# A change to a kernel

A Trainium2 kernel in Tile. Each change is traced through the code before it is run; then its result is given, and at the end why.

## The kernel

This version passes the check below. Lines that stand in the diff are not repeated here, as marked.

~~~python
from contextlib import ExitStack
import concourse.bass as bass
import concourse.tile as tile
from concourse import mybir
# ... lines 5 to 10 stand in the diff
PSUM = bass.MemoryType.PSUM
def merge(*lists):
    order = [
        ((i + 0.5) / len(steps), n, i) for n, steps in enumerate(lists) for i in range(len(steps))
    ]
    for _, n, i in sorted(order):
        lists[n][i]()
@with_exitstack
def kernel_body(
    ctx: ExitStack,
    tc: tile.TileContext,
    x: bass.AP,
    ctxT: bass.AP,
    mask: bass.AP,
    g_xattn: bass.AP,
    g_ffn: bass.AP,
    wq: bass.AP,
    wk: bass.AP,
    wv: bass.AP,
    wo: bass.AP,
    routerT: bass.AP,
    gate_w: bass.AP,
    gate_bT: bass.AP,
    up_w: bass.AP,
    up_bT: bass.AP,
    down_w: bass.AP,
    down_b: bass.AP,
    out: bass.AP,
):
    nc = tc.nc
    B, N, D = x.shape
    C, M = ctxT.shape[1], ctxT.shape[2]
    H, HD = 16, 16
    E, _, F = gate_w.shape
    KD = D // 128
    C1 = C - 128
    NG = H // 4
    R_MAX, R_MASK = HD, HD + 1
# ... lines 49 to 54 stand in the diff
    EPS = 1e-5
    BIG = 1e30
# ... lines 57 to 80 stand in the diff
    nc.gpsimd.memset(mhalf, -0.5)
    gates = const.tile([128, 2], F32)
    nc.sync.dma_start(out=gates[:, 0:1], in_=g_xattn.partition_broadcast(128))
    nc.sync.dma_start(out=gates[:, 1:2], in_=g_ffn.partition_broadcast(128))
    tg = const.tile([128, 2], F32)
# ... lines 86 to 101 stand in the diff
        mv = small.tile([N, nc.vector.BN_AGGR_DIM], F32, name="mv", tag="mv")
        nc.vector.bn_aggr(mv, stats)
        ve = small.tile([N, 1], F32, name="ve", tag="ve")
        nc.vector.tensor_scalar_add(ve, mv[:, 1:2], EPS)
        rstd = small.tile([N, 1], F32, name="rstd", tag="rstd")
        nc.gpsimd.tensor_tensor(rstd, ve, mhalf[:N], ALU.pow)
# ... lines 108 to 132 stand in the diff
        load_ctx(0)
        wv0 = ac.tile([128, D], F32)
        nc.sync.dma_start(out=wv0, in_=wv[0:128])
        wv1 = ac.tile([C1 + 1, D], F32)
        nc.gpsimd.memset(wv1[C1 : C1 + 1], 0.0)
        nc.sync.dma_start(out=wv1[0:C1], in_=wv[128:C])
        wop = ac.tile([128, NG, D], F32)
        nc.gpsimd.memset(wop, 0.0)
        for r in range(4):
            nc.sync.dma_start(
# ... lines 143 to 152 stand in the diff
            wqp[:, :, 0:HD], stage_q.rearrange("p k (h d) -> p (k h) d", d=HD)
        )
        wk0 = ac.tile([128, H, 32], F32)
        nc.gpsimd.memset(wk0, 0.0)
        nc.gpsimd.tensor_copy(
            wk0[:, :, 0:HD], stage_k[:, 0, :].rearrange("p (h d) -> p h d", d=HD)
        )
        wk1 = ac.tile([C1 + 1, H, 32], F32)
        nc.gpsimd.memset(wk1, 0.0)
        nc.gpsimd.tensor_copy(
            wk1[:C1, :, 0:HD], stage_k[:C1, 1, :].rearrange("p (h d) -> p h d", d=HD)
        )
        nc.gpsimd.memset(wk1[C1 : C1 + 1, :, R_MASK : R_MASK + 1], 1.0)
        id4 = ident.rearrange("p (r d) -> p r d", d=32)
        row_max = ac.tile([128, 1], F32)
        nc.vector.reduce_sum(row_max, id4[:, :, R_MAX], axis=AX.X)
        row_mask = ac.tile([128, 1], F32)
        nc.vector.reduce_sum(row_mask, id4[:, :, R_MASK], axis=AX.X)
        spread = ac.tile([128, 4, 32], F32)
        nc.vector.tensor_copy(
            spread, id4[:, :, R_MAX : R_MAX + 1].to_broadcast([128, 4, 32])
        )
        valid = ac.tile([B, 1], F32)
        nc.vector.reduce_max(valid, mu, axis=AX.X)
        valid_b = ac.tile([B, 128], F32)
        nc.vector.tensor_copy(valid_b, valid.to_broadcast([B, 128]))
        vps = ps_m.tile([128, 512], F32, name="vps", tag="m")
        nc.tensor.transpose(vps[:, :B], valid_b, ident[:B, :B])
        q_scale = ac.tile([128, B], F32)
# ... lines 182 to 193 stand in the diff
                xns[b] = a2.tile([N, D], F32, name=f"xn_{b}", tag="xn")
                layernorm(xs[b // GB][:, b % GB, :], xns[b])
            return run
        def before(b):
            s = st[b] = {}
            steps = []
            vt, mt = v_sb[b % 2], m_sb[b % 2]
# ... lines 201 to 206 stand in the diff
                    nc.tensor.transpose(
                        ps[:, k * N : (k + 1) * N],
                        xns[b][:, k * 128 : (k + 1) * 128],
                        ident[:N, :N],
                    )
                s["xnT"] = a2.tile([128, KD, N], F32, name=f"xnT_{b}", tag="xnT")
                nc.scalar.copy(s["xnT"].rearrange("p k n -> p (k n)"), ps[:, : KD * N])
            def qproj():
                ps = ps_m.tile([128, 512], F32, name=f"q_{b}", tag="m")
                for g in range(NG):
                    for k in range(KD):
                        nc.tensor.matmul(
                            ps[:, g * N : (g + 1) * N],
                            lhsT=wqp[:, k * H + 4 * g : k * H + 4 * g + 4, :],
                            rhs=s["xnT"][:, k, :],
                            start=(k == 0),
                            stop=(k == KD - 1),
                        )
                s["q1"] = a2.tile([128, NG * N], F32, name=f"q1_{b}", tag="q1")
                nc.vector.tensor_scalar(
                    s["q1"],
                    ps[:, : NG * N],
                    q_scale[:, b : b + 1],
                    q_bias[:, b : b + 1],
                    ALU.mult,
                    ALU.add,
                )
            def kproj(g):
                def run():
                    c0, c1 = ctx_tiles[b]
                    if g == 0:
                        s["k"] = a2.tile([128, NG, M], F32, name=f"k_{b}", tag="k")
                    ps = ps_m.tile([128, 512], F32, name=f"kp_{b}_{g}", tag="m")
                    for k, (w, c) in enumerate(((wk0, c0), (wk1, c1))):
                        nc.tensor.matmul(
                            ps[:, :M],
                            lhsT=w[:, 4 * g : 4 * g + 4, :],
                            rhs=c,
                            start=(k == 0),
                            stop=(k == 1),
                        )
                    nc.scalar.activation(s["k"][:, g, :], ps[:, :M], AF.Identity, bias=row_max)
                return run
            def vproj(c):
                def run():
                    c0, c1 = ctx_tiles[b]
                    ps = ps_m.tile([128, 512], F32, name=f"vp_{b}_{c}", tag="m")
                    for k, (w, t) in enumerate(((wv0, c0), (wv1, c1))):
                        nc.tensor.matmul(
                            ps[:KC, :D],
                            lhsT=t[:, c * KC : (c + 1) * KC],
                            rhs=w,
                            start=(k == 0),
                            stop=(k == 1),
                        )
                    nc.scalar.copy(
                        vt[:, c, :, 0:HD], ps[:KC, :D].rearrange("p (h d) -> p h d", d=HD)
                    )
                return run
            def row_maxima(g, r):
                def run():
                    ps = ps_s.tile([128, 512], F32, name=f"s_{b}_{g}_{r}", tag="s")
                    rows = slice(32 * r, 32 * r + 32)
                    nc.tensor.matmul(
                        ps[:N, :M],
                        lhsT=s["q1"][rows, g * N : (g + 1) * N],
                        rhs=s["k"][rows, g, :],
                        start=True,
                        stop=True,
                    )
                    nc.vector.reduce_max(
                        mt[:, g, r, R_MAX : R_MAX + 1], ps[:N, :M], axis=AX.X
                    )
                return run
            def q_less_max():
                ps = ps_m.tile([128, 512], F32, name=f"mt_{b}", tag="m")
                for g in range(NG):
                    nc.tensor.transpose(
                        ps[:, g * N : (g + 1) * N],
                        mt[:, g, :, :].rearrange("p r d -> p (r d)"),
                        ident[:N, :N],
                    )
                s["q2"] = a2.tile([128, NG * N], F32, name=f"q2_{b}", tag="q2")
                nc.vector.tensor_tensor(s["q2"], s["q1"], ps[:, : NG * N], ALU.subtract)
            steps += [load, xt, qproj]
            for g in range(NG):
                steps.append(kproj(g))
                if g < NKC:
                    steps.append(vproj(g))
                steps += [row_maxima(g, r) for r in range(4)]
                if g == 1 and b + 1 < B:
                    steps.append(norm(b + 1))
            steps.append(q_less_max)
            return steps
        def after(b):
            s = st[b]
            steps = []
            vt = v_sb[b % 2]
            pts = {}
            def scores(rp, c):
# ... lines 307 to 317 stand in the diff
                            rows = slice(32 * r, 32 * r + 32)
                            nc.tensor.matmul(
                                pss[r][:KC, g * N : (g + 1) * N],
                                lhsT=s["k"][rows, g, c * KC : (c + 1) * KC],
                                rhs=s["q2"][rows, g * N : (g + 1) * N],
                                start=True,
# ... lines 324 to 351 stand in the diff
            s = st[b]
            blk, bi = b // GB, b % GB
            xb = xs[blk][:, bi, :]
            def normalise():
                dps = ps_m.tile([128, 512], F32, name=f"d_{b}", tag="m")
                nc.tensor.matmul(
                    dps[:, : NG * N],
                    lhsT=spread.rearrange("p r d -> p (r d)"),
                    rhs=s["osb"],
# ... lines 361 to 369 stand in the diff
                for g in range(NG):
                    nc.tensor.matmul(
                        ps[:N, :D],
                        lhsT=s["on"][:, g * N : (g + 1) * N],
                        rhs=wop[:, g, :],
                        start=(g == 0),
                        stop=(g == NG - 1),
                    )
                nc.vector.scalar_tensor_tensor(
# ... lines 379 to 410 stand in the diff
                nc.vector.reduce_max(mx, lg, axis=AX.X)
                ex = small.tile([N, GB, E], F32, name="ex", tag="ex")
                nc.vector.tensor_tensor(ex, lg, wide(mx), ALU.subtract)
                nc.scalar.activation(ex, ex, AF.Exp)
                sm = small.tile([N, GB], F32, name="sm", tag="sm")
                nc.vector.reduce_sum(sm, ex, axis=AX.X)
                nc.vector.reciprocal(sm, sm)
                pr = small.tile([N, GB, E], F32, name="pr", tag="pr")
                nc.vector.tensor_tensor(pr, ex, wide(sm), ALU.mult)
                full = [N, GB, E, E]
                others = pr.unsqueeze(2).to_broadcast(full)
                own = pr.unsqueeze(3).to_broadcast(full)
                eq = small.tile(full, F32, name="eq", tag="eq", bufs=2)
                nc.vector.tensor_tensor(eq, others, own, ALU.is_equal)
                nc.vector.tensor_tensor(
                    eq, eq, tri.unsqueeze(1).to_broadcast(full), ALU.mult
                )
                gt = small.tile(full, F32, name="gt", tag="gt", bufs=2)
                nc.vector.tensor_tensor(gt, others, own, ALU.is_gt)
                nc.vector.tensor_tensor(gt, gt, eq, ALU.add)
                rank = small.tile([N, GB, E], F32, name="rank", tag="rank")
                nc.vector.reduce_sum(rank, gt, axis=AX.X)
                top = small.tile([N, GB, E], F32, name="top", tag="top")
                nc.vector.scalar_tensor_tensor(top, rank, 1.5, pr, ALU.is_lt, ALU.mult)
                tot = small.tile([N, GB], F32, name="tot", tag="tot")
# ... lines 436 to 453 stand in the diff
                    nc.tensor.matmul(
                        pb[:N, :D],
                        lhsT=pT[:, i * N : (i + 1) * N],
                        rhs=db,
# ... lines 458 to 464 stand in the diff
            return steps
        norm(0)()
        for b in range(-1, B + 1):
            merge(
                before(b + 1) if b + 1 < B else [],
# ... lines 470 to 539 stand in the diff
    from concourse.bass_utils import run_bass_kernel_spmd
    def bias_rows(a):
        e, f = a.shape
        return a.reshape(e * f // 128, 128).T
    a = {k: np.asarray(v) for k, v in inputs.items()}
    given = {
        "x": a["x"],
        "ctxT": a["ctx_768"].transpose(0, 2, 1),
        "mask": a["mask_BxS2_bf1"].view(np.uint8),
        "g_xattn": a["g_xattn"],
        "g_ffn": a["g_ffn"],
        "wq": a["L0_xattn_Wq"],
        "wk": a["L0_xattn_Wk"],
        "wv": a["L0_xattn_Wv"],
        "wo": a["L0_xattn_Wo"],
        "routerT": a["L0_ffn_router_w"].T,
        "gate_w": a["L0_ffn_gate_w"],
        "gate_bT": bias_rows(a["L0_ffn_gate_b"]),
        "up_w": a["L0_ffn_up_w"],
        "up_bT": bias_rows(a["L0_ffn_up_b"]),
        "down_w": a["L0_ffn_down_w"],
        "down_b": a["L0_ffn_down_b"],
    }
    nc = bacc.Bacc("TRN2", target_bir_lowering=False, num_devices=1)
    arrays, args = {}, []
    for name, v in given.items():
        v = np.ascontiguousarray(v)
        arrays[f"in_{name}_dram"] = v
        args.append(
            nc.dram_tensor(
                f"in_{name}_dram", v.shape, mybir.dt.from_np(v.dtype), kind="ExternalInput"
            ).ap()
        )
    args.append(nc.dram_tensor("out_dram", a["x"].shape, F32, kind="ExternalOutput").ap())
    with tile.TileContext(nc) as tc:
        kernel_body(tc, *args)
    r = run_bass_kernel_spmd(nc, [arrays], core_ids=[0])
    return r.results[0]["out_dram"]
~~~

## The check

Each version is built for the chip and then run in the instruction-level simulator with its race detector on. The run must end, and the outputs must be finite and agree with the reference within bounds. A version can fail by a data race, a semaphore race, a deadlock, NaN or inf, wrong values, a read of memory that it has not written, or a refusal by the build. The simulator fills memory that was never written with NaN and refuses most reads of bytes that still belong to an earlier tile. Tile gives a tile its slot at its first write; tiles of one tag take their slots in the order in which the code first writes them, while other ready work may be reordered; a deadlock over slots is found when the kernel is built.

## Change 1, to the kernel above

~~~diff
--- before.py
+++ after.py
@@ -5,6 +5,7 @@
 from concourse.masks import make_identity
 from concourse._compat import with_exitstack
 F32 = mybir.dt.float32
+I32 = mybir.dt.int32
 AF = mybir.ActivationFunctionType
 ALU = mybir.AluOpType
 AX = mybir.AxisListType
@@ -49,6 +50,13 @@
     KC = 125
     NKC = M // KC
     NF = F // 128
+    T = B * N
+    TOP = 2
+    BLK = 128
+    CAP = T
+    NBLK = TOP * T // BLK + E - 1
+    BMAX = CAP // BLK
+    W = D + 4
     GB = 4
     NB = B // GB
     TB = GB * N
@@ -57,24 +65,25 @@
     const = ctx.enter_context(tc.tile_pool(name="const", bufs=1))
     xp = ctx.enter_context(tc.tile_pool(name="xp", bufs=1))
     small = ctx.enter_context(tc.tile_pool(name="small", bufs=4))
-    wpool = ctx.enter_context(tc.tile_pool(name="w", bufs=3))
-    xs = [xp.tile([N, GB, D], F32, name=f"xs{i}", tag=f"xs{i}") for i in range(NB)]
-    xn2T = [xp.tile([128, KD, TB], F32, name=f"xn2T{i}", tag=f"xn2T{i}") for i in range(NB)]
-    probs = [xp.tile([N, GB, E], F32, name=f"probs{i}", tag=f"probs{i}") for i in range(NB)]
-    acc = [xp.tile([N, GB, D], F32, name=f"acc{i}", tag=f"acc{i}") for i in range(NB)]
+    wpool = ctx.enter_context(tc.tile_pool(name="w", bufs=1))
+    dram = ctx.enter_context(tc.tile_pool(name="dram", bufs=1, space=bass.MemoryType.DRAM))
+    xs = {}
     def load_x(i):
+        xs[i] = xp.tile([N, GB, D], F32, name=f"xs{i}", tag="xs", bufs=2)
         nc.sync.dma_start(
             out=xs[i], in_=x[i * GB : (i + 1) * GB].rearrange("b p d -> p b d")
         )
+    routed = dram.tile([E * CAP, W], F32, name="routed", tag="routed")
+    total = dram.tile([T + BLK, D], F32, name="total", tag="total")
+    bias_d = dram.tile([E, 2, F], F32, name="bias_d", tag="bias_d")
     load_x(0)
+    wg = wpool.tile([128, E, KD, F], F32, name="wg", tag="wg")
+    wu = wpool.tile([128, E, KD, F], F32, name="wu", tag="wu")
+    wd = wpool.tile([128, E, NF, D], F32, name="wd", tag="wd")
     def load_w(e):
-        wg = wpool.tile([128, KD, F], F32, name=f"wg{e}", tag="wg")
-        nc.sync.dma_start(out=wg, in_=gate_w[e].rearrange("(k p) f -> p k f", p=128))
-        wu = wpool.tile([128, KD, F], F32, name=f"wu{e}", tag="wu")
-        nc.sync.dma_start(out=wu, in_=up_w[e].rearrange("(k p) f -> p k f", p=128))
-        wd = wpool.tile([128, NF, D], F32, name=f"wd{e}", tag="wd")
-        nc.sync.dma_start(out=wd, in_=down_w[e].rearrange("(k p) d -> p k d", p=128))
-        return wg, wu, wd
+        nc.sync.dma_start(out=wg[:, e], in_=gate_w[e].rearrange("(k p) f -> p k f", p=128))
+        nc.sync.dma_start(out=wu[:, e], in_=up_w[e].rearrange("(k p) f -> p k f", p=128))
+        nc.sync.dma_start(out=wd[:, e], in_=down_w[e].rearrange("(k p) d -> p k d", p=128))
     ident = const.tile([128, 128], F32)
     make_identity(nc, ident)
     mhalf = const.tile([128, 1], F32)
@@ -86,16 +95,39 @@
     nc.scalar.activation(tg, gates, AF.Tanh)
     rwT = const.tile([128, KD, E], F32)
     nc.sync.dma_start(out=rwT, in_=routerT.rearrange("(k p) e -> p k e", p=128))
-    gb = const.tile([128, E * NF], F32)
-    nc.sync.dma_start(out=gb, in_=gate_bT)
-    ub = const.tile([128, E * NF], F32)
-    nc.sync.dma_start(out=ub, in_=up_bT)
     db = const.tile([E, D], F32)
     nc.sync.dma_start(out=db, in_=down_b)
     tri = const.tile([N, E, E], F32)
     nc.gpsimd.memset(tri, 0.0)
     for e in range(1, E):
         nc.gpsimd.memset(tri[:, e, 0:e], 1.0)
+    ones = const.tile([128, 128], F32)
+    nc.gpsimd.memset(ones, 1.0)
+    ahead = const.tile([N, N], F32)
+    nc.gpsimd.affine_select(
+        out=ahead, in_=ones[:N, :N], compare_op=ALU.is_gt, fill=0.0, base=0,
+        pattern=[[1, N]], channel_multiplier=-1,
+    )
+    region = const.tile([N, GB, E], F32)
+    for e in range(E):
+        nc.gpsimd.memset(region[:, :, e : e + 1], float(e * CAP))
+    number_i = const.tile([N, B], I32)
+    nc.gpsimd.iota(number_i, pattern=[[N, B]], base=0, channel_multiplier=1)
+    number = const.tile([N, B], F32)
+    nc.gpsimd.tensor_copy(number, number_i)
+    lane_i = const.tile([128, 1], I32)
+    nc.gpsimd.iota(lane_i, pattern=[[0, 1]], base=0, channel_multiplier=1)
+    lane = const.tile([128, 1], F32)
+    nc.gpsimd.tensor_copy(lane, lane_i)
+    index_i = const.tile([128, NBLK], I32)
+    nc.gpsimd.iota(index_i, pattern=[[1, NBLK]], base=0, channel_multiplier=0)
+    index = const.tile([128, NBLK], F32)
+    nc.gpsimd.tensor_copy(index, index_i)
+    routed_n = const.tile([N, E], F32)
+    nc.gpsimd.memset(routed_n, 0.0)
+    clear = const.tile([128, D], F32)
+    nc.gpsimd.memset(clear, 0.0)
+    nc.gpsimd.dma_start(out=total[T : T + BLK], in_=clear)
     def layernorm(src, dst):
         stats = small.tile([N, nc.vector.BN_STATS_DIM], F32, name="stats", tag="stats")
         nc.vector.bn_stats(stats, src)
@@ -108,25 +140,28 @@
         nc.vector.tensor_scalar(dst, src, mv[:, 0:1], rstd, ALU.subtract, ALU.mult)
     with tc.tile_pool(name="aconst", bufs=1) as ac, tc.tile_pool(
         name="a2", bufs=2
-    ) as a2, tc.tile_pool(name="pt", bufs=6) as ptp, tc.tile_pool(
+    ) as a2, tc.tile_pool(name="pt", bufs=3) as ptp, tc.tile_pool(
         name="ps_s", bufs=2, space=PSUM
     ) as ps_s, tc.tile_pool(name="ps_t", bufs=3, space=PSUM) as ps_t, tc.tile_pool(
         name="ps_m", bufs=2, space=PSUM
     ) as ps_m, tc.tile_pool(name="ps_o", bufs=1, space=PSUM) as ps_o:
-        stage_q = a2.tile([128, KD, D], F32, name="stage_q", tag="stage")
+        stage_q = a2.tile([128, KD, D], F32, name="stage_q", tag="k")
         nc.sync.dma_start(out=stage_q, in_=wq.rearrange("(k p) d -> p k d", p=128))
-        stage_k = a2.tile([128, KD, D], F32, name="stage_k", tag="stage")
+        stage_k = a2.tile([128, KD, D], F32, name="stage_k", tag="k")
         nc.sync.dma_start(out=stage_k[:, 0, :], in_=wk[0:128])
         nc.sync.dma_start(out=stage_k[:C1, 1, :], in_=wk[128:C])
+        stage_b = a2.tile([128, 2, E * NF], F32, name="stage_b", tag="stage_b", bufs=1)
+        nc.sync.dma_start(out=stage_b[:, 0, :], in_=gate_bT)
+        nc.sync.dma_start(out=stage_b[:, 1, :], in_=up_bT)
         ctx_tiles = {}
         mu = ac.tile([B, M], mybir.dt.uint8)
         nc.sync.dma_start(out=mu, in_=mask)
         mb = ac.tile([B, M], F32)
         nc.vector.tensor_scalar(mb, mu, 1.0, BIG, ALU.subtract, ALU.mult)
         def load_ctx(b):
-            c0 = a2.tile([128, M], F32, name=f"c0_{b}", tag="c0", bufs=3)
+            c0 = a2.tile([128, M], F32, name=f"c0_{b}", tag="c0", bufs=2)
             nc.sync.dma_start(out=c0, in_=ctxT[b, 0:128])
-            c1 = a2.tile([C1 + 1, M], F32, name=f"c1_{b}", tag="c1", bufs=3)
+            c1 = a2.tile([C1 + 1, M], F32, name=f"c1_{b}", tag="c1", bufs=2)
             nc.sync.dma_start(out=c1[0:C1], in_=ctxT[b, 128:C])
             nc.sync.dma_start(out=c1[C1 : C1 + 1], in_=mb[b : b + 1])
             ctx_tiles[b] = (c0, c1)
@@ -143,10 +178,8 @@
                 out=wop[32 * r : 32 * r + HD],
                 in_=wo.rearrange("(g r d) n -> r d g n", r=4, d=HD)[r],
             )
-        for i in range(1, NB):
-            load_x(i)
+        load_x(1)
         load_ctx(1)
-        ws = [load_w(e) for e in range(2)]
         wqp = ac.tile([128, KD * H, 32], F32)
         nc.gpsimd.memset(wqp, 0.0)
         nc.gpsimd.tensor_copy(
@@ -182,12 +215,21 @@
         nc.vector.tensor_scalar_mul(q_scale, vps[:, :B], HD**-0.5)
         q_bias = ac.tile([128, B], F32)
         nc.vector.tensor_scalar_mul(q_bias, vps[:, :B], row_mask)
+        for i in range(2):
+            bps = ps_m.tile([128, 512], F32, name=f"bps{i}", tag="m")
+            nc.tensor.transpose(bps[: E * NF, :128], stage_b[:, i, :], ident)
+            bsb = a2.tile([E * NF, 128], F32, name=f"bsb{i}", tag="bsb", bufs=1)
+            nc.vector.tensor_copy(bsb, bps[: E * NF, :128])
+            nc.sync.dma_start(
+                out=bias_d[:, i, :].rearrange("e (k p) -> e k p", p=128), in_=bsb
+            )
         v_sb = [ac.tile([KC, NKC, H, 32], F32, name=f"v{i}", tag=f"v{i}") for i in range(2)]
         m_sb = [ac.tile([N, NG, 4, 32], F32, name=f"m{i}", tag=f"m{i}") for i in range(2)]
         for i in range(2):
             nc.gpsimd.memset(v_sb[i], 1.0)
             nc.gpsimd.memset(m_sb[i], 0.0)
         st = {}
+        rows, lgs = {}, {}
         xns = {}
         def norm(b):
             def run():
@@ -201,6 +243,10 @@
             def load():
                 if b + 2 < B:
                     load_ctx(b + 2)
+                if b % GB == 0 and 0 < b // GB < NB - 1:
+                    load_x(b // GB + 1)
+                if b % 2 == 0:
+                    load_w(b // 2)
             def xt():
                 ps = ps_m.tile([128, 512], F32, name=f"xt_{b}", tag="m")
                 for k in range(KD):
@@ -307,11 +353,8 @@
                 def run():
                     rs = (2 * rp, 2 * rp + 1)
                     pss = {}
+                    pts[rp, c] = ptp.tile([KC, 2, NG * N], F32, name=f"pt_{b}_{rp}_{c}", tag="pt")
                     for r in rs:
-                        if c == 0:
-                            pts[r] = ptp.tile(
-                                [KC, NKC, NG * N], F32, name=f"pt_{b}_{r}", tag="pt"
-                            )
                         pss[r] = ps_t.tile([128, 512], F32, name=f"st_{b}_{r}_{c}", tag="st")
                     for g in range(NG):
                         for r in rs:
@@ -324,28 +367,30 @@
                                 stop=True,
                             )
                     for r in rs:
-                        nc.scalar.activation(pts[r][:, c, :], pss[r][:KC, : NG * N], AF.Exp)
+                        nc.scalar.activation(pts[rp, c][:, r % 2, :], pss[r][:KC, : NG * N], AF.Exp)
                 return run
-            def values(g):
+            def values(rp, c):
                 def run():
-                    if g == 0:
+                    if rp == 0 and c == 0:
                         s["o"] = ps_o.tile([128, 512], F32, name=f"o_{b}", tag="o")
-                    for c in range(NKC):
-                        for r in range(4):
+                    for g in range(NG):
+                        for r in (2 * rp, 2 * rp + 1):
                             nc.tensor.matmul(
                                 s["o"][32 * r : 32 * r + 32, g * N : (g + 1) * N],
                                 lhsT=vt[:, c, 4 * g + r, :],
-                                rhs=pts[r][:, c, g * N : (g + 1) * N],
-                                start=(c == 0),
+                                rhs=pts[rp, c][:, r % 2, g * N : (g + 1) * N],
+                                start=(c == 0 and g == 0),
                                 stop=(c == NKC - 1),
                                 skip_group_check=True,
                             )
                 return run
             def evacuate():
-                s["osb"] = a2.tile([128, NG * N], F32, name=f"osb_{b}", tag="osb")
+                s["osb"] = a2.tile([128, NG * N], F32, name=f"osb_{b}", tag="osb", bufs=1)
                 nc.scalar.copy(s["osb"], s["o"][:, : NG * N])
-            steps += [scores(rp, c) for rp in range(2) for c in range(NKC)]
-            steps += [values(g) for g in range(NG)]
+            steps += [scores(0, c) for c in range(NKC)]
+            for c in range(NKC):
+                steps += [scores(1, c), values(0, c)]
+            steps += [values(1, c) for c in range(NKC)]
             steps.append(evacuate)
             return steps
         def last(b):
@@ -361,9 +406,9 @@
                     start=True,
                     stop=True,
                 )
-                rd = a2.tile([128, NG * N], F32, name=f"rd_{b}", tag="rd")
+                rd = a2.tile([128, NG * N], F32, name=f"rd_{b}", tag="rd", bufs=1)
                 nc.vector.reciprocal(rd, dps[:, : NG * N])
-                s["on"] = a2.tile([128, NG * N], F32, name=f"on_{b}", tag="on")
+                s["on"] = a2.tile([128, NG * N], F32, name=f"on_{b}", tag="on", bufs=1)
                 nc.gpsimd.tensor_tensor(s["on"], s["osb"], rd, ALU.mult)
             def project():
                 ps = ps_m.tile([128, 512], F32, name=f"pr_{b}", tag="m")
@@ -379,32 +424,33 @@
                     xb, ps[:N, :D], tg[:N, 0:1], xb, ALU.mult, ALU.add
                 )
             def norm2():
-                s["xn2"] = a2.tile([N, D], F32, name=f"xn2_{b}", tag="xn2")
-                layernorm(xb, s["xn2"])
+                if bi == 0:
+                    rows[blk] = [
+                        a2.tile([N, GB, W], F32, name=f"row{k}_{blk}", tag=f"row{k}", bufs=1)
+                        for k in range(TOP)
+                    ]
+                    lgs[blk] = a2.tile([N, GB, E], F32, name=f"lgs_{blk}", tag="lgs", bufs=1)
+                layernorm(xb, rows[blk][0][:, bi, :D])
+                nc.gpsimd.tensor_copy(rows[blk][1][:, bi, :D], rows[blk][0][:, bi, :D])
             def x2t():
                 ps = ps_m.tile([128, 512], F32, name=f"x2t_{b}", tag="m")
                 for k in range(KD):
                     nc.tensor.transpose(
                         ps[:, k * N : (k + 1) * N],
-                        s["xn2"][:, k * 128 : (k + 1) * 128],
+                        rows[blk][0][:, bi, k * 128 : (k + 1) * 128],
                         ident[:N, :N],
                     )
-                nc.scalar.copy(
-                    xn2T[blk][:, :, bi * N : (bi + 1) * N],
-                    ps[:, : KD * N].rearrange("p (k n) -> p k n", k=KD),
-                )
+                rt = a2.tile([128, KD, N], F32, name=f"rt_{b}", tag="rt", bufs=1)
+                nc.scalar.copy(rt.rearrange("p k n -> p (k n)"), ps[:, : KD * N])
+                lp = ps_m.tile([128, 512], F32, name=f"lg_{b}", tag="m")
+                for k in range(KD):
+                    nc.tensor.matmul(
+                        lp[:N, :E], lhsT=rt[:, k, :], rhs=rwT[:, k, :],
+                        start=(k == 0), stop=(k == KD - 1),
+                    )
+                nc.vector.tensor_copy(lgs[blk][:, bi, :], lp[:N, :E])
             def route():
-                ps = ps_m.tile([128, 512], F32, name=f"lg_{blk}", tag="m")
-                for i in range(GB):
-                    for k in range(KD):
-                        nc.tensor.matmul(
-                            ps[:N, i * E : (i + 1) * E],
-                            lhsT=xn2T[blk][:, k, i * N : (i + 1) * N],
-                            rhs=rwT[:, k, :],
-                            start=(k == 0),
-                            stop=(k == KD - 1),
-                        )
-                lg = ps[:N, : GB * E].rearrange("p (b e) -> p b e", e=E)
+                lg = lgs[blk]
                 def wide(t):
                     return t.unsqueeze(2).to_broadcast([N, GB, E])
                 mx = small.tile([N, GB], F32, name="mx", tag="mx")
@@ -436,18 +482,73 @@
                 nc.vector.reduce_sum(tot, top, axis=AX.X)
                 nc.vector.tensor_scalar_add(tot, tot, 1e-9)
                 nc.vector.reciprocal(tot, tot)
-                nc.vector.tensor_tensor(probs[blk], top, wide(tot), ALU.mult)
+                pv = small.tile([N, TOP, GB, E], F32, name="pv", tag="pv", bufs=2)
+                nc.vector.tensor_tensor(pv[:, 0], top, wide(tot), ALU.mult)
+                ch = small.tile([N, TOP, GB, E], F32, name="ch", tag="ch", bufs=2)
+                nc.vector.tensor_scalar(ch[:, 0], rank, 0.5, None, ALU.is_lt)
+                sel = small.tile([N, GB, E], F32, name="sel", tag="sel")
+                nc.vector.tensor_scalar(sel, rank, 1.5, None, ALU.is_lt)
+                nc.vector.tensor_tensor(ch[:, 1], sel, ch[:, 0], ALU.subtract)
+                upto = small.tile([N, GB, E], F32, name="upto", tag="upto")
+                nc.vector.tensor_copy(upto[:, 0], routed_n)
+                for i in range(1, GB):
+                    nc.vector.tensor_tensor(upto[:, i], upto[:, i - 1], sel[:, i - 1], ALU.add)
+                nc.vector.tensor_tensor(routed_n, upto[:, GB - 1], sel[:, GB - 1], ALU.add)
+                pos = ps_m.tile([128, 512], F32, name=f"pos_{blk}", tag="m")
+                for k, (w, r) in enumerate(((ahead, sel), (ones[:N, :N], upto))):
+                    nc.tensor.matmul(
+                        pos[:N, : GB * E],
+                        lhsT=w,
+                        rhs=r.rearrange("p b e -> p (b e)"),
+                        start=(k == 0),
+                        stop=(k == 1),
+                    )
+                nc.vector.tensor_tensor(
+                    pv[:, 1],
+                    pos[:N, : GB * E].rearrange("p (b e) -> p b e", e=E),
+                    region,
+                    ALU.add,
+                )
+                slot = small.tile([N, TOP, GB], I32, name="slot", tag="slot", bufs=2)
+                for k in range(TOP):
+                    both = small.tile([N, 2, GB, E], F32, name="both", tag="both", bufs=2)
+                    nc.vector.tensor_tensor(
+                        both, pv, ch[:, k].unsqueeze(1).to_broadcast([N, 2, GB, E]), ALU.mult
+                    )
+                    picked = small.tile([N, 2, GB], F32, name="picked", tag="picked")
+                    nc.vector.reduce_sum(picked, both, axis=AX.X)
+                    row = rows[blk][k]
+                    nc.vector.tensor_scalar(
+                        row[:, :, D], picked[:, 0], tg[:N, 1:2], None, ALU.mult
+                    )
+                    nc.vector.tensor_copy(
+                        row[:, :, D + 1], number[:, blk * GB : (blk + 1) * GB]
+                    )
+                    nc.vector.tensor_copy(slot[:, k], picked[:, 1])
+                for i in range(GB):
+                    for k in range(TOP):
+                        ins = nc.gpsimd.indirect_dma_start(
+                            out=routed,
+                            out_offset=bass.IndirectOffsetOnAxis(slot[:, k, i : i + 1], 0),
+                            in_=rows[blk][k][:, i, :],
+                            in_offset=None,
+                        )
+                        tc.declare_no_dep(
+                            ins.ins, group="routed", reason="no two tokens share a row"
+                        )
+                        tc.add_to_no_dep_group("routed", ins.ins)
+                s["probs"] = pv
             def down_bias():
                 ps = ps_m.tile([128, 512], F32, name=f"pT_{blk}", tag="m")
                 for i in range(GB):
                     nc.tensor.matmul(
                         ps[:E, i * N : (i + 1) * N],
-                        lhsT=probs[blk][:, i, :],
+                        lhsT=s["probs"][:, 0, i, :],
                         rhs=ident[:N, :N],
                         start=True,
                         stop=True,
                     )
-                pT = small.tile([E, TB], F32, name="pT", tag="pT", bufs=2)
+                pT = small.tile([E, TB], F32, name="pT", tag="pT", bufs=1)
                 nc.scalar.copy(pT, ps[:E, :TB])
                 for i in range(GB):
                     pb = ps_m.tile([128, 512], F32, name=f"pb_{blk}_{i}", tag="m")
@@ -458,7 +559,14 @@
                         start=True,
                         stop=True,
                     )
-                    nc.scalar.copy(acc[blk][:, i, :], pb[:N, :D])
+                    xi = xs[blk][:, i, :]
+                    nc.vector.scalar_tensor_tensor(
+                        xi, pb[:N, :D], tg[:N, 1:2], xi, ALU.mult, ALU.add
+                    )
+                nc.sync.dma_start(
+                    out=total[blk * TB : (blk + 1) * TB].rearrange("(b p) d -> p b d", p=N),
+                    in_=xs[blk],
+                )
             steps = [normalise, project, norm2, x2t]
             if bi == GB - 1:
                 steps += [route, down_bias]
@@ -470,70 +578,186 @@
                 after(b) if 0 <= b < B else [],
                 last(b - 1) if b > 0 else [],
             )
-    with tc.tile_pool(name="h", bufs=2) as hp, tc.tile_pool(
-        name="sg", bufs=3
-    ) as sgp, tc.tile_pool(name="ps_g", bufs=2, space=PSUM) as ps_g, tc.tile_pool(
-        name="ps_u", bufs=3, space=PSUM
-    ) as ps_u, tc.tile_pool(name="ps_d", bufs=3, space=PSUM) as ps_d:
-        def hidden(e, blk):
-            wg, wu, _ = ws[e]
-            h = hp.tile([128, NF, TB], F32, name=f"h_{e}_{blk}", tag="h")
+    with tc.tile_pool(name="plan", bufs=1) as plan, tc.tile_pool(
+        name="rows", bufs=3
+    ) as rp, tc.tile_pool(name="h", bufs=2) as hp, tc.tile_pool(
+        name="ps_g", bufs=2, space=PSUM
+    ) as ps_g, tc.tile_pool(name="ps_x", bufs=2, space=PSUM) as ps_x, tc.tile_pool(
+        name="ps_d", bufs=2, space=PSUM
+    ) as ps_d:
+        cps = ps_d.tile([128, 512], F32, name="cps", tag="d")
+        nc.tensor.matmul(cps[:, :E], lhsT=ones[:N, :], rhs=routed_n, start=True, stop=True)
+        count = plan.tile([128, E], F32)
+        nc.vector.tensor_copy(count, cps[:, :E])
+        full = [128, E, BMAX]
+        more = plan.tile(full, F32)
+        nc.vector.scalar_tensor_tensor(
+            more,
+            index[:, :BMAX].unsqueeze(1).to_broadcast(full),
+            float(BLK),
+            count.unsqueeze(2).to_broadcast(full),
+            ALU.mult,
+            ALU.is_lt,
+        )
+        nb = plan.tile([128, E], F32)
+        nc.vector.reduce_sum(nb, more, axis=AX.X)
+        end = plan.tile([128, E], F32)
+        nc.vector.tensor_copy(end[:, 0:1], nb[:, 0:1])
+        for e in range(1, E):
+            nc.vector.tensor_tensor(
+                end[:, e : e + 1], end[:, e - 1 : e], nb[:, e : e + 1], ALU.add
+            )
+        full = [128, NBLK, E]
+        def by_expert(t):
+            return t.unsqueeze(1).to_broadcast(full)
+        past = plan.tile(full, F32)
+        nc.vector.tensor_tensor(
+            past, by_expert(end), index.unsqueeze(2).to_broadcast(full), ALU.is_le
+        )
+        expert = plan.tile([128, NBLK], F32)
+        nc.vector.reduce_sum(expert, past, axis=AX.X)
+        work = plan.tile(full, F32)
+        nc.vector.tensor_tensor(work, past, by_expert(nb), ALU.mult)
+        before_n = plan.tile([128, NBLK], F32)
+        nc.vector.reduce_sum(before_n, work, axis=AX.X)
+        which = plan.tile([128, NBLK], F32)
+        nc.vector.tensor_tensor(which, index, before_n, ALU.subtract)
+        own = plan.tile(full, F32)
+        lag = plan.tile([128, NBLK, E - 1], F32)
+        nc.vector.tensor_scalar(own[:, :, 0:1], past[:, :, 0:1], -1.0, 1.0, ALU.mult, ALU.add)
+        nc.vector.tensor_tensor(
+            own[:, :, 1:E], past[:, :, 0 : E - 1], past[:, :, 1:E], ALU.subtract
+        )
+        nc.vector.tensor_tensor(work, own, by_expert(count), ALU.mult)
+        rows_n = plan.tile([128, NBLK], F32)
+        nc.vector.reduce_sum(rows_n, work, axis=AX.X)
+        left = plan.tile([128, NBLK], F32)
+        nc.vector.scalar_tensor_tensor(
+            left, which, -float(BLK), rows_n, ALU.mult, ALU.add
+        )
+        valid = plan.tile([128, NBLK], mybir.dt.uint8)
+        nc.vector.tensor_tensor(
+            valid, lane.to_broadcast([128, NBLK]), left, ALU.is_lt
+        )
+        nc.vector.tensor_scalar(expert, expert, float(E - 1), None, ALU.min)
+        nc.vector.tensor_scalar(
+            which, which, float(BMAX - 1), float(BLK), ALU.min, ALU.mult
+        )
+        nc.vector.scalar_tensor_tensor(
+            which, expert, float(CAP), which, ALU.mult, ALU.add
+        )
+        expert_i = plan.tile([128, NBLK], I32)
+        nc.vector.tensor_copy(expert_i, expert)
+        first_i = plan.tile([128, NBLK], I32)
+        nc.vector.tensor_copy(first_i, which)
+        spare = plan.tile([128, 1], F32)
+        nc.vector.tensor_scalar(spare, lane, float(T), None, ALU.add)
+        st = {}
+        PE, SP = mybir.EngineType.PE, mybir.EngineType.SP
+        def load(j):
+            s = st[j] = {}
+            at = nc.values_load(
+                first_i[0:1, j : j + 1], engines=[SP], min_val=0, max_val=E * CAP - BLK
+            )
+            ex = nc.values_load(
+                expert_i[0:1, j : j + 1], engines=[SP], min_val=0, max_val=E - 1
+            )
+            s["x"] = rp.tile([BLK, W], F32, name=f"x_{j}", tag="x")
+            nc.sync.dma_start(out=s["x"], in_=routed[bass.ds(at, BLK), :])
+            s["b"] = rp.tile([BLK, 2, F], F32, name=f"b_{j}", tag="b")
+            nc.sync.dma_start(
+                out=s["b"],
+                in_=bias_d[bass.ds(ex, 1)]
+                .rearrange("o k f -> o (k f)")
+                .partition_broadcast(BLK)
+                .rearrange("p o (k f) -> p (o k) f", k=2),
+            )
+        def turn(j):
+            s = st[j]
+            ps = ps_x.tile([128, 512], F32, name=f"xt_{j}", tag="t")
+            for k in range(KD):
+                nc.tensor.transpose(
+                    ps[:, k * BLK : (k + 1) * BLK], s["x"][:, k * 128 : (k + 1) * 128], ident
+                )
+            s["xT"] = rp.tile([128, KD, BLK], F32, name=f"xT_{j}", tag="xT")
+            nc.scalar.copy(s["xT"].rearrange("p k n -> p (k n)"), ps[:, : KD * BLK])
+            to = rp.tile([BLK, 1], F32, name=f"to_{j}", tag="to")
+            nc.vector.tensor_copy(to, spare)
+            nc.vector.copy_predicated(to, valid[:, j : j + 1], s["x"][:, D + 1 : D + 2])
+            s["to"] = rp.tile([BLK, 1], I32, name=f"toi_{j}", tag="toi")
+            nc.vector.tensor_copy(s["to"], to)
+        def hidden(j):
+            s = st[j]
+            ex = nc.values_load(
+                expert_i[0:1, j : j + 1], engines=[PE], min_val=0, max_val=E - 1
+            )
+            s["e"] = ex
+            ps = ps_g.tile([128, 2, 512], F32, name=f"gu_{j}", tag="gu")
+            for i, w in enumerate((wg, wu)):
+                for k in range(KD):
+                    nc.tensor.matmul(
+                        ps[:, i, :F],
+                        lhsT=s["xT"][:, k, :],
+                        rhs=w[:, bass.ds(ex, 1), k, :].rearrange("p o f -> p (o f)"),
+                        start=(k == 0),
+                        stop=(k == KD - 1),
+                    )
+            gu = hp.tile([BLK, 2, F], F32, name=f"gu_{j}", tag="gu")
+            for i in range(2):
+                nc.vector.tensor_tensor(gu[:, i], ps[:, i, :F], s["b"][:, i], ALU.add)
+            sg = hp.tile([BLK, F], F32, name=f"sg_{j}", tag="sg")
+            nc.scalar.activation(sg, gu[:, 0], AF.Silu)
+            s["h"] = hp.tile([BLK, F], F32, name=f"h_{j}", tag="h")
+            nc.vector.tensor_tensor(s["h"], sg, gu[:, 1], ALU.mult)
+        def turn_h(j):
+            s = st[j]
+            ps = ps_x.tile([128, 512], F32, name=f"ht_{j}", tag="t")
             for f in range(NF):
-                cols = slice(f * 128, (f + 1) * 128)
-                i = e * NF + f
-                pg = ps_g.tile([128, 512], F32, name=f"pg_{e}_{blk}_{f}", tag="g")
-                pu = ps_u.tile([128, 512], F32, name=f"pu_{e}_{blk}_{f}", tag="u")
-                for w, p in ((wg, pg), (wu, pu)):
-                    for k in range(KD):
-                        nc.tensor.matmul(
-                            p[:, :TB],
-                            lhsT=w[:, k, cols],
-                            rhs=xn2T[blk][:, k, :],
-                            start=(k == 0),
-                            stop=(k == KD - 1),
-                        )
-                sg = sgp.tile([128, TB], F32, name=f"sg_{e}_{blk}_{f}", tag="sg")
-                nc.scalar.activation(sg, pg[:, :TB], AF.Silu, bias=gb[:, i : i + 1])
-                nc.vector.scalar_tensor_tensor(
-                    h[:, f, :], pu[:, :TB], ub[:, i : i + 1], sg, ALU.add, ALU.mult
+                nc.tensor.transpose(
+                    ps[:, f * BLK : (f + 1) * BLK], s["h"][:, f * 128 : (f + 1) * 128], ident
                 )
-            return h
-        def down(e, blk, h):
-            wd = ws[e][2]
-            a = acc[blk]
-            for i in range(GB):
-                pd = ps_d.tile([128, 512], F32, name=f"pd_{e}_{blk}_{i}", tag="d")
-                for f in range(NF):
-                    nc.tensor.matmul(
-                        pd[:N, :D],
-                        lhsT=h[:, f, i * N : (i + 1) * N],
-                        rhs=wd[:, f, :],
-                        start=(f == 0),
-                        stop=(f == NF - 1),
-                    )
-                nc.vector.scalar_tensor_tensor(
-                    a[:, i, :], pd[:N, :D], probs[blk][:, i, e : e + 1], a[:, i, :],
-                    ALU.mult, ALU.add,
+            s["hT"] = hp.tile([128, NF, BLK], F32, name=f"hT_{j}", tag="hT")
+            nc.scalar.copy(s["hT"].rearrange("p k n -> p (k n)"), ps[:, : NF * BLK])
+        def down(j):
+            s = st[j]
+            pd = ps_d.tile([128, 512], F32, name=f"pd_{j}", tag="d")
+            for f in range(NF):
+                nc.tensor.matmul(
+                    pd[:, :D],
+                    lhsT=s["hT"][:, f, :],
+                    rhs=wd[:, bass.ds(s["e"], 1), f, :].rearrange("p o d -> p (o d)"),
+                    start=(f == 0),
+                    stop=(f == NF - 1),
                 )
-            if e == E - 1:
-                af = a.rearrange("p b d -> p (b d)")
-                nc.vector.scalar_tensor_tensor(
-                    af, af, tg[:N, 1:2], xs[blk].rearrange("p b d -> p (b d)"),
-                    ALU.mult, ALU.add,
-                )
-                nc.sync.dma_start(
-                    out=out[blk * GB : (blk + 1) * GB].rearrange("b p d -> p b d"), in_=a
-                )
-        pending = None
-        for e in range(E):
-            if e + 2 < E:
-                ws.append(load_w(e + 2))
-            for blk in range(NB):
-                h = hidden(e, blk)
-                if pending is not None:
-                    down(*pending)
-                pending = (e, blk, h)
-        down(*pending)
+            y = hp.tile([BLK, D], F32, name=f"y_{j}", tag="y")
+            nc.vector.tensor_scalar(y, pd[:, :D], s["x"][:, D : D + 1], None, ALU.mult)
+            nc.gpsimd.indirect_dma_start(
+                out=total,
+                out_offset=bass.IndirectOffsetOnAxis(s["to"], 0),
+                in_=y,
+                in_offset=None,
+                compute_op=ALU.add,
+            )
+        with tc.manual_schedule(engines={PE, SP}):
+            load(0)
+            load(1)
+            turn(0)
+            for j in range(NBLK + 2):
+                if j + 2 < NBLK:
+                    load(j + 2)
+                if j < NBLK:
+                    hidden(j)
+                if j + 1 < NBLK:
+                    turn(j + 1)
+                if 0 <= j - 2:
+                    down(j - 2)
+                if 0 <= j - 1 < NBLK:
+                    turn_h(j - 1)
+        ot = out.rearrange("b n d -> (b n) d")
+        for i in range(NB):
+            nc.sync.dma_start(
+                out=ot[i * TB : (i + 1) * TB], in_=total[i * TB : (i + 1) * TB]
+            )
 def kernel(**inputs):
     import numpy as np
     import concourse.bacc as bacc
~~~

### Trace

1. The diff, hunk by hunk.
- Constants: `I32`, `T`, `CAP = T`, `NBLK`, `BMAX`, `W = D + 4`.
- Pools: `w` goes to one buffer holding all experts. `xs` becomes a ring of two. DRAM tiles `routed [E*CAP, W]`, `total [T+BLK, D]` and `bias_d` are new.
- Constants in SBUF: `ones`, `ahead`, `region`, `number`, `lane`, `index`, `routed_n`, `clear`. The tail of `total` is cleared.
- Attention: `pt` goes 6 to 3, `c0`/`c1` 3 to 2, and the staging tiles share tag `k`. `stage_b` is transposed into `bias_d`.
- `load` now also issues `load_x` and `load_w`.
- `scores` and `values` are regrouped by `(rp, c)`, and `start` is set only for `c == 0 and g == 0`.
- `norm2`, `x2t` and `route` write `rows[blk]`, `lgs`, `pv`, `ch`, `slot`, then scatter into `routed`. `down_bias` stores `xs` to `total`.
- The second phase computes a plan, then runs blocks with dynamic row and expert offsets, scatter-adding into `total`. The end copies `total` to `out`.

2. Ring `xs`, two slots. `load_x(0)` and `load_x(1)` fill them. `before(4)` calls `load_x(2)`, traced in the pass b=3, while `xs[0]` is still used by `last(3)` in the pass b=4. Can the SP queue block there? The first write of `xs2` is held back for its slot while ready work, the store of `xs[0]` included, may be placed before it. Nothing that `last(3)` needs depends on `xs2`, whose first reader is `norm(8)`. No cycle appears. `c0`/`c1` are similar: `load_ctx(b+2)` waits for `kproj`/`vproj` of b, which need only ctx b.

3. Ring `pt`, three slots. The order is `scores(0, c)` for all c, then `scores(1,0), values(0,0)`. With NKC = 2, the live tiles are (0,0), (0,1), (1,0), exactly three. (1,1) takes the slot that `values(0,0)` frees. For a larger NKC, `values(0,0)` needs only tile (0,0), `vt` and the slot of tag `o` that `evacuate` of the batch before frees, so it is ready work that may move ahead. M is not printed, but no cycle is forced.

4. Accumulation in `s["o"]`. For row group r, the first matmul has c=0, g=0 and `start=True`. The Trainium skill's PSUM page says that this clears the bits over the bank on the quadrants written. For c=0, g=1..3 the bits of those columns are clear, so the matmul overwrites; for c≥1 it adds. Group r touches only partitions 32r..32r+31, so rp=1's later start does not clear rp=0's bits. Values are sound.

5. PSUM space in the second phase: `ps_g` tiles are [128,2,512] fp32, 2 banks each, times 2 buffers = 4. `ps_x` adds 2 and `ps_d` 2: eight banks. Each matmul writes `ps[:, i, :F]`, one bank. In the first phase the pool counts are unchanged at 2+3+2+1.

6. Ranking and positions. `ahead[p, n]` keeps one where n - p > 0, so `lhsT=ahead` counts the earlier tokens of the same batch. `ones.T @ upto` adds everything chosen in earlier batches. `upto` starts from `routed_n` and is advanced by `sel`. Adding `region = e*CAP` gives unique rows below E*CAP, since an expert receives at most T rows. The scatter's unique-index demand is met.

7. The plan. `nb` counts blocks with index*128 < count, and `end` is the running sum. `expert` counts experts whose `end` is ≤ the block index, and `which` is the index minus the earlier blocks. `own` is one for the owning expert: 1 - past[0], then past[e-1] - past[e]. `left = rows_n - 128*which`. For a block past the last, `own` is all zero, hence `left` ≤ 0 and no lane is valid. `lag` is never accessed, so it takes no slot. NBLK covers every partial block: the sum of ceil(count/128) is at most 2T/128 + E - 1.

8. The scatter-add targets. Valid lanes take the token number from column D+1 and the others take T + lane. Targets are distinct within one DMA. `total[T:T+BLK]` is cleared and rows 0..T-1 come from `down_bias`. Two successive adds touch overlapping parts of `total` and are not put in the no-dependency group, so they stay ordered.

9. The bytes of a row. Who writes all W = D + 4 columns of `rows[blk][k]`? The writes printed are these:
- `layernorm(xb, rows[blk][0][:, bi, :D])`
- `nc.gpsimd.tensor_copy(rows[blk][1][:, bi, :D], ...)`
- `row[:, :, D]`
- `row[:, :, D + 1]`

Columns D+2 and D+3 have no writer. The scatter reads `in_=rows[blk][k][:, i, :]`, all D+4 columns. For blk=0, i=0, k=0 it reads two fp32 words per partition, 8 bytes, that this tile never had. For blk=1 the tile of tag `row0`, with `bufs=1`, sits in the same slot. Its last two columns again have no write, so the read covers bytes left from an earlier holder or never filled. This holds on every schedule.

10. The rows of `routed`. Only 2T of E*CAP rows are scattered to; no clearing write of `routed` is printed, unlike `clear` into `total`. `load(j)` reads `routed[bass.ds(at, BLK), :]`, 128 whole rows. In the last block of an expert whose count is not a multiple of 128, the rows past the count were never written. Does `valid` protect them? `copy_predicated` guards only the target index. `nc.tensor.transpose(ps..., s["x"]...)` and the matmuls take the unwritten rows. Token rows stay apart if the transpose only moves data, and the results go to the scrap rows of `total`. The output could therefore stay finite, but the read of unwritten memory and the NaN on the way remain.

11. Remaining places. `values_load` reads `first_i` and `expert_i` after their copies, within the declared bounds: the largest start is (E-1)*CAP + (BMAX-1)*128 = E*CAP - 128. `x` is live from `load(j)` to `down(j)`. With three slots, `load(j+2)` in trip j needs the slot of j-1, whose `down(j-1)` is written only in trip j+1. Under `manual_schedule(engines={PE, SP})` SP waits there while PE proceeds. `hidden(j)` and `turn(j+1)` need only loads j and j+1, issued earlier; `down(j-1)` then frees the slot, so there is no cycle. `xT`, `hT` and `h` are released within a trip or two. The store of `bsb`, shaped [E*NF,128], into a three-dimensional view has an equal element count; whether the builder takes the shapes is not settled by the printed lines.

12. Weighing. Ordering, PSUM and plan arithmetic appear sound. The certain fault met first is the first scatter of `route`, which reads columns D+2 and D+3 of a row tile that nothing writes. The read of unwritten `routed` rows follows in the second phase. The forecast is a failure by an unwritten read, with NaN on the way as the nearest alternative. Some chance remains that a copy of unused bytes is tolerated, since neither the pad columns nor the scrap rows reach the output.

Verdict before the run: it reads memory that it has not written, or goes out of bounds (chance of passing: 42 in 100).

### Result

The version deadlocked.

~~~text
DeadlockException: Deadlock detected!
Tile to_6_5583 (needed by I-5584, InstTensorCopy from kernel.py::685) is waiting for a slot of tag 'to' of pool 'rows' (bufs=3); all of that tag's slots are held by to_3_5364, to_4_5437, to_5_5510.
Tile x_3_5270 (needed by I-5271, InstDMACopy from kernel.py::666) is waiting for a slot of tag 'x' of pool 'rows' (bufs=3); all of that tag's slots are held by x_0_5156, x_1_5180, x_2_5214.
If the tiles on a line above must be live at the same time, raise bufs= for their tag or give some of them another tag.
  line 798, in kernel: with tile.TileContext(nc) as tc:
~~~

## Trying a fix

The message says that `x_3` needs a slot of tag `x`, held by `x_0`, `x_1` and `x_2`, and `to_6` one of `to`, held by `to_3` to `to_5`. A row tile lives until `down` reads `s["x"][:, D : D + 1]`. The change fixes PE order with `manual_schedule`: trip j=2 writes `turn(3)` before `down(0)`. `turn(3)` transposes `x_3`, whose load waits for `x_0`, which only `down(0)` lets go; PE cannot reach it. The `to` line follows, since `copy_predicated` on `to_3` reads `x_3`. In general `turn(j + 1)` needs the slot of `x_{j-2}`. A repair must put that release earlier on PE or give `x` a fourth slot. Moving `down(j - 2)` up takes no space, and its `hT` comes from trip j-1.

~~~diff
--- before.py
+++ after.py
@@ -748,8 +748,8 @@
                 if j < NBLK:
                     hidden(j)
+                if 0 <= j - 2:
+                    down(j - 2)
                 if j + 1 < NBLK:
                     turn(j + 1)
-                if 0 <= j - 2:
-                    down(j - 2)
                 if 0 <= j - 1 < NBLK:
                     turn_h(j - 1)
~~~

Before `turn(j + 1)` PE now passes `down(j - 2)`, so three `x` slots suffice and the `to` ring drains. `toi` may wait for a scatter, but no PE work before that scatter needs it. `b`, `hT`, `h` and the PSUM rings are released in earlier trips. No space is added. The remaining risk is what the deadlock hid: pad columns D+2 and D+3 and unfilled `routed` rows are read unwritten, though their values reach only scrap rows of `total`. Chance of passing: 73 in 100.

The patched version read memory that it had not written, or went out of bounds.

~~~text
RuntimeError: Attempt to read data for sbuf tensor row0_0_794 (id: 109) accessed memory that's partially uninitialized
~~~

### A second try, on top of the first

The run shows the deadlock gone and a fault it hid. The message names `row0_0`, the `row{k}_{blk}` tile for k=0, blk=0, read while partially uninitialized. `W = D + 4` makes a row D+4 words, but `layernorm` fills only `:D`, and `route` fills `D` and `D + 1`. The scatter's `in_=rows[blk][k][:, i, :]` takes all W, so columns D+2 and D+3 have no writer. Step 9 holds. No printed line uses them, so `W = D + 2` is enough and needs no extra write. Step 10 is the same slip in DRAM: 2T scattered rows lie in E*CAP, yet `load` reads 128 whole rows, unfilled ones included. This repair fills `routed` before the scatters, with a zero tile W wide.

~~~diff
--- before.py
+++ after.py
@@ -57,5 +57,5 @@
     NBLK = TOP * T // BLK + E - 1
     BMAX = CAP // BLK
-    W = D + 4
+    W = D + 2
     GB = 4
     NB = B // GB
@@ -126,7 +126,9 @@
     routed_n = const.tile([N, E], F32)
     nc.gpsimd.memset(routed_n, 0.0)
-    clear = const.tile([128, D], F32)
+    clear = const.tile([128, W], F32)
     nc.gpsimd.memset(clear, 0.0)
-    nc.gpsimd.dma_start(out=total[T : T + BLK], in_=clear)
+    nc.gpsimd.dma_start(out=total[T : T + BLK], in_=clear[:, :D])
+    for i in range(E * BMAX):
+        nc.sync.dma_start(out=routed[i * BLK : (i + 1) * BLK], in_=clear)
     def layernorm(src, dst):
         stats = small.tile([N, nc.vector.BN_STATS_DIM], F32, name="stats", tag="stats")
~~~

Every column of a row now has a writer, and every row of `routed` holds zeros or a token when `load` reads it. The fills stay outside the group `routed`, so the scatters should wait for them; how the group treats later members is the main risk. `clear` grows by two words per partition, while each row tile shrinks by eight. A further fault hidden in the second phase cannot be excluded, but its arithmetic traces soundly. Chance of passing: 75 in 100.

The patched version passed the check.

The run confirms the reordered loop, the narrower row and the fill together, in the simulator and not on a chip. It cures the fault. The fill of `routed` was never tested alone. "A repair must" names two ways; reading column D before `down` is a third. Pad values do not "reach only scrap rows": `y` never uses them.

## Why change 1 failed

A tile waits for a slot of its tag, by the message; `tc.manual_schedule(engines={PE, SP})` keeps PE in written order. The PE work that the freeing instruction waits for may therefore not stand behind PE work that needs the waiting tile. Here the last reader of `x_0` is the `nc.vector.tensor_scalar` that writes `y`, and it waits for the matmuls of `down(0)`. Before the change, `xn2T` stayed resident and no manual schedule held PE.

The second rule is the check's: a plain or indirect DMA that runs out of an SBUF tile reads every byte that its source pattern covers, used later or not, so each needs a writer. `xn2T` had no pad columns.

On a chip. The build stops while the instructions are being ordered, so no program exists and nothing reaches a chip.

The trace in hindsight. Step 11 went wrong. It correctly found that `load(j+2)` needs the slot of j-1 and that `down(j-1)` comes in trip j+1. It then closed with "`hidden(j)` and `turn(j+1)` need only loads j and j+1, issued earlier". That took a load standing earlier in the text for one that has a slot. Writing out one trip from the loop shows `turn(j + 1)` in front of `down(j - 2)`, and counting gives four live `x` tiles against `bufs=3`. The step also left out `toi`, which is held until the scatter in `down`.

The verdict rested on steps 9 and 10, and step 12 took the first scatter for the fault met first. The build stopped before any read could be checked. Step 9 was borne out once the deadlock was gone. The unwritten rows of step 10 were filled in the same patch as the pad columns were dropped, so no run shows what they alone would have brought. The patched version has neither gap.

To carry over. When a software pipeline runs under a fixed engine order, list each ring tile's first write and last reader in that order, and check that whatever the reader freeing the slot for tile j+bufs waits for on the ordered engine comes before the first instruction on that engine that needs tile j+bufs.
